# A change to a kernel

A Trainium2 kernel in raw Bass. Each change is traced through the code before it is run; then its result is given, and at the end why.

## The inputs

From the reference program:

~~~python
kernel_name = 'mk_prb_d2_jaxref_r8_2aea45'
~~~

The reference program's inputs, by name, type and shape:

~~~text
L0_attn_qkv: float32 [8, 256, 256]
L0_attn_in_proj: float32 [768, 256]
L0_attn_in_proj_bias: float32 [768]
L0_attn_out_w: float32 [256, 256]
L0_attn_out_b: float32 [256]
L0_attn_alibi_slopes: float32 [16]
L0_ffn_Wg: float32 [8, 256, 256]
L0_ffn_Wu: float32 [8, 256, 256]
L0_ffn_Wd: float32 [8, 256, 256]
L0_ffn_Wr: float32 [256, 8]
L0_ffn_temperature: float32 [1]
L1_attn_Wq: float32 [16, 256, 16]
L1_attn_bq: float32 [16, 16]
L1_attn_Wk: float32 [16, 256, 16]
L1_attn_bk: float32 [16, 16]
L1_attn_Wv: float32 [16, 256, 16]
L1_attn_bv: float32 [16, 16]
L1_attn_Wo: float32 [256, 256]
L1_attn_bo: float32 [256]
L1_ffn_W1: float32 [1024, 256]
L1_ffn_b1: float32 [1024]
L1_ffn_W2: float32 [256, 1024]
L1_ffn_b2: float32 [256]
~~~

## The kernel

This version passes the check below. Parts that the changes do not touch are left out, as marked.

~~~python
from contextlib import ExitStack
import numpy as np
import concourse.bass as bass
from concourse import mybir
F32 = mybir.dt.float32
F16 = mybir.dt.float16
BF16 = mybir.dt.bfloat16
I32 = mybir.dt.int32
ALU = mybir.AluOpType
ACT = mybir.ActivationFunctionType
AX = mybir.AxisListType
R_MAX = bass.bass_isa.ReduceOp.max
R_ADD = bass.bass_isa.ReduceOp.add
P = 128
B, S, D = 8, 256, 256
H, C = 16, 16
NT = S // P
NK = D // P
E, F = 8, 256
NF = F // P
HID = 1024
NH = HID // P
PAD = 32
G4 = P // PAD
VB = P + C
SPLITS = 6
KR = SPLITS * C
EPS = 1e-5
CLAMP = 1e-10
MASKED = -1e30
BIG = 3e38
WSCALE = 16.0
GOLD_C = 1.0 / np.e
GOLD_LO = 0.5 - np.log(4.0 / 3.0)
GOLD_HI = 0.5
QMAX = 7.0
ROUND = 1.5 * 2.0 ** 23
BANKED = {"tr0", "q0", "k0", "v0", "gate", "up", "down", "op0",
          "tr1", "w1", "q1", "k1", "v1", "w2", "op1"}
RING = 3
NORM_LAG, TURN_LAG, VALUE_LAG = 1, 3, 1
PROBS = 8
TURNED = 8
LAG = {"scalar": {"score": 4, "m1": 1, "up": 4, "q0": 1, "turn": 1, "up:1": 5, "value:1": 0, "turn:4": 0},
# ... lines 45 to 50 left out
    def head(s):
        if s <= last:
            out.append(("score", s, 0))
        if first <= s - NORM_LAG <= last:
            out.append(("norm", s - NORM_LAG, 0))
        t = s - TURN_LAG
        if first <= t <= last:
            out.append(("turn", t, 0))
        t -= VALUE_LAG
        if first <= t <= last and t % G4 == G4 - 1:
            out.append(("value", t // G4, 0))
# ... lines 62 to 67 left out
FIRST_ORDER = """
# ... lines 69 to 75 left out
STEADY_ORDER = """
# ... lines 77 to 81 left out
LAST_ORDER = """
# ... lines 83 to 87 left out
FINAL_ORDER = """
# ... lines 89 to 92 left out
def order_of(text, last):
    out = []
    for word in text.split():
        name, _, arg = word.lstrip("+").partition(":")
        if name.isdigit():
            out.append(int(name))
        else:
            out.append((name, int(arg or 0), int(word.startswith("+")) - int(name in BLOCK1)))
    return with_heads(out, last)
SPLIT = [("qk", 0), ("gu", 0), ("wd", 0), ("gu", 1), ("gu", 2), ("wd", 2), ("gu", 3), ("gu", 4), ("wd", 4), ("gu", 5),
         ("gu", 6), ("wd", 6), ("gu", 7), ("qk", 1)]
def uses(order):
    return sum(s[0] in BANKED for s in order)
ORDERS = {"first": order_of(FIRST_ORDER, 31), "steady": order_of(STEADY_ORDER, 31),
          "last": order_of(LAST_ORDER, 31), "final": order_of(FINAL_ORDER, 15)}
USES_STEADY = uses(ORDERS["steady"])
assert USES_STEADY % RING == 0
ROUNDS = USES_STEADY // RING
STEADY = B - 2
USES_BEFORE = {"first": 0, "steady": uses(ORDERS["first"]), "last": uses(ORDERS["first"]) + USES_STEADY * STEADY}
USES_BEFORE["final"] = USES_BEFORE["last"] + uses(ORDERS["last"])
PASS_OF = {"first": 0, "steady": 1, "last": B - 1, "final": B}
TERN_STEPS = 6
ACC_STEPS = E + 1
class Index:
    def __init__(self, reg, off):
        self.reg, self.off = reg, off
    def plus(self, d):
        return Index(self.reg, self.off + d)
    def at(self, per, extra=0):
        v = self.off * per + extra
        return v if self.reg is None else self.reg * per + v
class Stage:
    def __init__(self, kind, step, it):
        self.name, self.arg, d = step
        self.kind, self.it, self.n = kind, it, it.plus(d)
        self.bank = self.filled = self.before = self.place = None
def stages(kind, it, lag, users=None):
    if users is None:
        users = last_users(kind, it)
    out, place, after_down = [], 0, {}
    use = USES_BEFORE[kind]
    for step in ORDERS[kind]:
        st = Stage(kind, step, it)
        if st.name in BANKED:
# ... lines 138 to 143 left out
        if st.name in ("down", "op0"):
# ... lines 145 to 149 left out
    late = [i + lag.get(f"{st.name}:{st.arg}", lag.get(st.name, 0)) for i, st in enumerate(out)]
    return [out[i] for i in sorted(range(len(out)), key=lambda i: (late[i], i))]
def last_users(kind, it):
    users = [None] * RING
    if kind != "first":
        for st in stages("last" if kind == "final" else "steady", it.plus(-1), {}, [None] * RING):
            if st.bank is not None:
                users[st.bank] = st
    return users
def head_block(st):
    return {"first": 0, "final": 1}.get(st.kind, st.arg // H)
def set_block(st):
    return {"first": 0, "final": 1}.get(st.kind, st.arg // (H // G4))
def batch_of(st, block):
    return st.it if block == 0 else st.it.plus(-1)
def heads_before(st, extra=0):
    return st.it.at(2 * H, st.arg - H + extra)
def sets_before(st, extra=0):
    return st.it.at(2 * H // G4, st.arg - H // G4 + extra)
def at_before(st):
    return st.it.at(2 * NK, st.arg // 2 - NK)
def at_of_block(st, block):
    end = 2 * NK if (block == 1) != (st.kind in ("first", "final")) else NK
    return st.it.at(2 * NK, end - NK)
def ahead(n):
    return n.plus(1)
def wait(eng, sem, value):
    if not (isinstance(value, int) and value <= 0):
        eng.wait_ge(sem, value)
def settle(eng, passed):
    eng.sem_inc(passed, 1)
def run_passes(eng, do, before_block1, lag):
    for st in stages("first", Index(None, 0), lag):
        do(st)
    before_block1()
    with eng.Fori(0, STEADY) as j:
        for st in stages("steady", Index(j, 1), lag):
            do(st)
    for st in stages("last", Index(None, B - 1), lag):
        do(st)
    for st in stages("final", Index(None, B), lag):
        do(st)
def two_blocks(nc, x, wqk0, bqk0, wv0, vb0, wo0, ob0, slopes, wg, wu, wd, temp,
               wqk1, bqk1, wv1, vb1, wo1, ob1, w1t, b1c, w2t, b2, out):
    with ExitStack() as ctx:
        def sb(name, shape, dt=F32):
            return ctx.enter_context(nc.sbuf_tensor(name, shape, dt))
        def sem(name):
            return ctx.enter_context(nc.semaphore(name))
        score_ps = [ctx.enter_context(nc.psum_tensor(f"score_ps{i}", [P, 512], F32)) for i in range(2)]
        turn_ps = [ctx.enter_context(nc.psum_tensor(f"turn_ps{i}", [P, 512], F32)) for i in range(2)]
        value_ps = ctx.enter_context(nc.psum_tensor("value_ps", [P, 512], F32))
        gen_ps = [ctx.enter_context(nc.psum_tensor(f"gen_ps{i}", [P, 512], F32)) for i in range(RING)]
        gu_hi = sb("gu_hi", [P, E, 2, NK, F], F16)
        gu_lo = sb("gu_lo", [P, E, 2, NK, F], F16)
        wd_hi = sb("wd_hi", [P, E, NF, D], F16)
        wd_lo = sb("wd_lo", [P, E, NF, D], F16)
        qk_hi = [sb(f"qk_hi{l}", [P, NK, 2 * D], F16) for l in range(2)]
        qk_lo = [sb(f"qk_lo{l}", [P, NK, 2 * D], F16) for l in range(2)]
        wv_sb = [sb("wv0_sb", [P, NK, D + E]), sb("wv1_sb", [P, NK, D])]
        wo_sb = [sb(f"wo{l}_sb", [P, NK, D]) for l in range(2)]
        t1_sb = sb("t1_sb", [P, NK, HID], F16)
        t2_sb = sb("t2_sb", [P, NH, D], F16)
        bqk = [sb(f"bqk{l}", [P, 4]) for l in range(2)]
        vb = [sb(f"vb{l}_sb", [P, D]) for l in range(2)]
        ob = [sb(f"ob{l}_sb", [P, D]) for l in range(2)]
        b2_sb = sb("b2_sb", [P, D])
        b1_sb = sb("b1_sb", [P, NH])
        slope_sb = sb("slope_sb", [P, H])
        half_t = sb("half_t", [P, 1])
        minus_half = sb("minus_half", [P, NT])
        before = sb("before", [P, E, E])
        ident = sb("ident", [P, P])
# ... lines 223 to 227 left out
        stats = sb("stats", [P, NT, 6])
        mv = [sb(f"mv{l}", [P, NT, 2]) for l in range(2)]
        var = [sb(f"var{l}", [P, NT]) for l in range(2)]
        rstd = [sb(f"rstd{l}", [P, NT]) for l in range(2)]
        xt = sb("xt", [P, NK, S])
        xt_hi = sb("xt_hi", [P, NK, S], F16)
        xt_lo = sb("xt_lo", [P, NK, S], F16)
        xe_hi = sb("xe_hi", [P, NK, S], F16)
        xe_lo = sb("xe_lo", [P, NK, S], F16)
        rest = sb("rest", [P, 2, 2, S])
        parts = sb("parts", [P, 2, 3, 2, S], BF16)
        q_stack = [sb(f"q_stack{i}", [KR, H // 2, S], BF16) for i in range(2)]
        k_stack = [sb(f"k_stack{i}", [KR, H // 2, S], BF16) for i in range(2)]
        v_sb = [sb(f"v{l}_sb", [P, NT, H // G4, VB]) for l in range(2)]
        probs = sb("probs", [P, PROBS, 3 * P])
        nmax = sb("nmax", [P, PROBS, 2])
        esum = sb("esum", [P, PROBS, 2])
        rsum = sb("rsum", [P, PROBS, 2])
        pt = sb("pt", [P, 1 + 3 * TURNED, P])
        at = [sb(f"at{l}", [P, NK, S]) for l in range(2)]
        tanh_sb = sb("tanh_sb", [P, NF * S])
        gated = sb("gated", [P, NF * S])
        hid0 = sb("hid0", [P, 2, NF, S])
        h0_hi = sb("h0_hi", [P, 2, NF, S], F16)
        h0_lo = sb("h0_lo", [P, 2, NF, S], F16)
        hid1 = sb("hid1", [P, NH, S])
        h1_parts = sb("h1_parts", [P, 2, NH, S], F16)
        yx_sb = sb("yx_sb", [P, 2, NT, D])
        y_sb, x2_sb = yx_sb[:, 0], yx_sb[:, 1]
        r_tanh = sb("r_tanh", [P, NT, E])
        r_in = sb("r_in", [P, NT, E])
        r_zone = sb("r_zone", [P, NT, E])
        r_zone2 = sb("r_zone2", [P, NT, E])
        r_d = sb("r_d", [P, NT, E])
        r_dist = sb("r_dist", [P, NT, E])
        r_e1 = sb("r_e1", [P, NT, E])
        r_e2 = sb("r_e2", [P, NT, E])
# ... lines 265 to 286 left out
        scr = [[nc.dram_tensor(f"scr_{n}{l}", (SPLITS, C * H, S), BF16).ap() for n in "qk"] for l in range(2)]
        y_dram = nc.dram_tensor("y_dram", (B * NT, P, D), F32).ap()
        x2_dram = nc.dram_tensor("x2_dram", (B * NT, P, D), F32).ap()
# ... lines 290 to 332 left out
        s_xe = sem("s_xe")
        s_tg = sem("s_tg")
        s_ga = sem("s_ga")
        s_h0 = sem("s_h0")
        s_h0h = sem("s_h0h")
        s_h0l = sem("s_h0l")
        s_acc = sem("s_acc")
        s_h1 = sem("s_h1")
        s_h1h = sem("s_h1h")
        s_h1l = sem("s_h1l")
        s_y = sem("s_y")
        s_ym = sem("s_ym")
        s_x2 = sem("s_x2")
        s_sc = sem("s_sc")
        s_mx = sem("s_mx")
        s_ex = sem("s_ex")
        s_rz = sem("s_rz")
        s_nm = sem("s_nm")
        s_tn = sem("s_tn")
        s_ev = sem("s_ev")
        s_pv = sem("s_pv")
        s_at = sem("s_at")
        s_q = sem("s_q")
        s_qp = sem("s_qp")
        s_qa = sem("s_qa")
        s_qs = sem("s_qs")
        s_qo = sem("s_qo")
        RT = 25
        TERN = 10
        NC = 9
        POOL_IDENT, POOL_BEFORE, POOL_REL, POOL_PT = 2, 4, 7, 9
        SET_HALF, SET_BQ, SET_REL, SET_BIAS0 = 3, 5, 6, 6 + H
        def last_batch(n):
            return n.reg is None and n.off == B - 1
        def residual1(n):
            return xb[0] if last_batch(n) else xb[1]
        def split_parts(i):
            what, a = SPLIT[i]
            if what == "qk":
                return [w[a][:].rearrange("p k n -> p (k n)") for w in (qk_hi, qk_lo)]
            if what == "gu":
                return [w[:, a].rearrange("p m k f -> p (m k f)") for w in (gu_hi, gu_lo)]
            return [w[:, a:a + 2].rearrange("p e k d -> p (e k d)") for w in (wd_hi, wd_lo)]
# ... lines 376 to 391 left out
        def _(sp):
            def load_x(n):
                wait(sp, s_xl[0], n.at(1))
                if n.reg is not None:
                    settle(sp, s_sp)
                sp.dma_start(x0[:], x_tiles[:, bass.ds(n.at(NT), NT), :]).then_inc(s_x, 16)
# ... lines 398 to 411 left out
            def store_parts(l, n):
                wait(sp, s_pl[l], n.at(1, 1))
                flat = parts[:].rearrange("p a s m n -> p a s (m n)")
                for a, (lo, hi) in enumerate(((0, 3), (3, 5), (5, 6))):
                    sp.dma_start(scr[l][0][lo:hi].rearrange("s (p m) n -> p s (m n)", p=P),
                                 flat[:, 0, 0:hi - lo]).then_inc(s_scr[l], 16)
                    sp.dma_start(scr[l][1][lo:hi].rearrange("s (p m) n -> p s (m n)", p=P),
                                 flat[:, 1, a:a + 1].broadcast_to([P, hi - lo, 2 * S])).then_inc(s_scr[l], 16)
            def load_stack(l, n, it, u):
                wait(sp, s_scr[l], (n if l == 0 else ahead(n)).at(96, 96))
                if n.reg is not None:
                    settle(sp, s_sp)
                wait(sp, s_sc, it.at(2 * H, 8 * (u - 1) - H))
                half = slice(8 * (u % 2), 8 * (u % 2) + 8)
                for src, dst in zip(scr[l], (q_stack, k_stack)):
                    sp.dma_start(dst[u % 2][:], src.rearrange("s (c h) n -> (s c) h n", h=H)[:, half, :])\
                      .then_inc(s_stack[u % 2], 16)
            def do(st):
# ... lines 430 to 444 left out
                if name == "fetch":
                    sp.wait_ge(s_acc, NT * ACC_STEPS * B)
                    sp.wait_ge(s_yw, 16 * B)
                    sp.wait_ge(s_x2w, 16 * B)
# ... lines 449 to 455 left out
                if name == "w2" and st.arg == NT - 1 and st.kind != "final":
                    wait(sp, s_y, ahead(n).at(NT, NT))
                    if n.reg is not None:
                        settle(sp, s_sp)
                    sp.dma_start(y_tiles[:, bass.ds(n.at(NT), NT), :], y_sb).then_inc(s_yw, 16)
                if name == "op1" and st.arg == NT - 1:
                    wait(sp, s_x2, ahead(n).at(NT, NT))
                    if st.kind == "final":
                        sp.dma_start(out_tiles[:, NT * (B - 1):NT * B, :], x2_sb).then_inc(s_out, 16)
# ... lines 465 to 492 left out
        def _(pool):
            pool.memset(ident[:], 0.0).then_inc(s_pool, 1)
            pool.wait_ge(s_pool, 1)
            pool.affine_select(out=ident[:], in_=ident[:], compare_op=ALU.not_equal, fill=1.0, base=0,
# ... lines 497 to 506 left out
            pool.memset(minus_half[:], -0.5).then_inc(s_pool, 1)
            pool.memset(pt[:, 0], CLAMP).then_inc(s_pool, 1)
            pool.wait_ge(s_pool, POOL_PT)
            def load_weights():
                for l, w in enumerate((wo0, wo1)):
                    for r in range(2):
                        for j in range(G4):
                            row = PAD * j + C * r
                            pool.dma_start(wo_sb[l][row:row + C, :, :],
                                           w.rearrange("(g r j c) d -> r j c g d", r=2, j=G4, c=C)[r, j]).then_inc(s_wo, 16)
                pool.dma_start(w1_raw.rearrange("p (k n) -> p k n", k=NK),
                               w1t.rearrange("(k p) n -> p k n", p=P)).then_inc(s_w1, 16)
                pool.dma_start(w2_raw.rearrange("p (a n) -> p a n", a=NH),
                               w2t.rearrange("(a p) n -> p a n", p=P)).then_inc(s_w1, 16)
            def do(st):
                n, name = st.n, st.name
                if name in ("ln0a", "ln1a"):
# ... lines 524 to 527 left out
                    if l == 0:
                        wait(pool, s_x, n.at(16, 16))
                        wait(pool, s_acc, n.at(NT * ACC_STEPS, NT - NT * ACC_STEPS))
                    else:
                        wait(pool, s_acc, n.at(NT * ACC_STEPS, NT * ACC_STEPS))
                        if not last_batch(n):
                            wait(pool, s_x2, ahead(n).at(NT))
                    for t in range(NT):
                        pool.tensor_tensor(total[:, t], src[:, t], ob[l][:], ALU.add).then_inc(s_xb[l], 1)
                    wait(pool, s_st[l], n.at(5, 5))
                    pool.tensor_tensor(rstd[l][:], var[l][:], minus_half[:], ALU.pow).then_inc(s_rstd[l], 1)
# ... lines 539 to 581 left out
        def _(act):
            for l, bias in enumerate((ob0, ob1)):
                act.dma_start(ob[l][:], bias.partition_broadcast(P)).then_inc(s_ob, 16)
            small = [(bqk[0][:], bqk0), (half_t[:], temp.partition_broadcast(P)), (vb[0][:], vb0.partition_broadcast(P)),
                     (slope_sb[:], slopes.partition_broadcast(P)), (bqk[1][:], bqk1), (vb[1][:], vb1.partition_broadcast(P)),
# ... lines 587 to 592 left out
            def do(st):
                n, name, b = st.n, st.name, st.bank
                g = gen_ps[b] if b is not None else None
                if name == "split":
                    i = st.arg
                    act.wait_ge(s_raw[i % 2], 16 * sum(2 if what == "gu" else 1 for what, _ in SPLIT[i % 2:i + 1:2]))
                    act.activation(split_parts(i)[0], raw[i % 2], ACT.Copy, scale=WSCALE).then_inc(s_hi, 1)
                if name in ("tr0", "tr1"):
                    l = int(name[2])
                    wait(act, full[b], st.filled)
                    wait(act, s_xe, n.at(2) if l == 0 else n.at(2, 2 if last_batch(n) else 4))
                    act.activation(xt[:].rearrange("p k s -> p (k s)"), g[:, :], ACT.Copy).then_inc(s_xh[l], 1)
                    act.activation(xt_hi[:].rearrange("p k s -> p (k s)"), g[:, :], ACT.Copy).then_inc(s_xh[l], 1)
                if name in ("q0", "k0", "q1", "k1"):
                    l, a = int(name[1]), "qk".index(name[0])
                    if n.reg is None and n.off == 0 and l == 0 and a == 0:
                        act.wait_ge(s_set, SET_BQ)
                    if a == 0:
# ... lines 611 to 613 left out
                        else:
                            wait(act, s_scr[1], ahead(n).at(96))
                            wait(act, s_scr[0], 96 * B if last_batch(n) else n.at(96, 192))
                    wait(act, full[b], st.filled)
                    scale = (float(C) ** -0.5 if a == 0 else 1.0) / WSCALE
                    for m in range(2):
                        act.activation(rest[:, a, m], g[:, S * m:S * m + S], ACT.Identity, scale=scale,
                                       bias=bqk[l][:, 2 * a + m:2 * a + m + 1]).then_inc(s_ph[l], 1)
                    wait(act, s_ph[l], n.at(6, 3 * a + 2))
                    act.activation(parts[:, a, 0], rest[:, a], ACT.Copy).then_inc(s_ph[l], 1)
                if name in ("m0", "m1"):
                    l = int(name[1])
                    wait(act, s_pr[l], n.at(1, 1))
                    act.activation(parts[:, :, 1], rest[:], ACT.Copy).then_inc(s_pm[l], 1)
                if name == "v0":
                    t = st.arg
# ... lines 630 to 643 left out
                if name == "up":
                    wait(act, s_h0, n.at(E, st.arg + 1))
                    wait(act, s_acc, n.at(NT * ACC_STEPS, NT * st.place))
                    act.activation(h0_hi[:, st.arg % 2], hid0[:, st.arg % 2], ACT.Copy).then_inc(s_h0h, 1)
                if name == "w1":
                    if st.arg == 0:
                        wait(act, s_h1l, ahead(n).at(NH // 2))
                    wait(act, full[b], st.filled)
                    for j in range(2):
                        a = 2 * st.arg + j
                        act.activation(hid1[:, a], g[:, S * j:S * j + S], ACT.Gelu,
                                       bias=b1_sb[:, a:a + 1], scale=alpha[:, 0:1]).then_inc(s_h1, 1)
                if name == "h1":
                    a = 2 * st.arg
                    if a == 0:
                        wait(act, s_y, ahead(n).at(NT))
                    wait(act, s_h1, n.at(NH, a + 2))
                    act.activation(h1_parts[:, 0, a:a + 2], hid1[:, a:a + 2], ACT.Copy).then_inc(s_h1h, 1)
                if name == "score":
                    s = st.arg
                    k = s % PROBS
                    wait(act, s_mx, heads_before(st, 1))
                    for lo, hi, j in ((0, S, 0), (S, S + P, 1)):
                        last = act.activation(probs[:, k, lo:hi], probs[:, k, lo:hi], ACT.Exp, scale=-1.0,
                                              bias=nmax[:, k, j:j + 1], accum_out=esum[:, k, j:j + 1])
                    last.then_inc(s_ex, 1)
                if name == "turn":
                    s = st.arg
                    wait(act, s_tn, heads_before(st, 1))
                    wait(act, s_pv, st.it.at(2 * H // G4, s // G4 - H // G4 - 1))
                    slot = 1 + 3 * (s % TURNED)
                    act.activation(pt[:, slot:slot + 3].rearrange("p t q -> p (t q)"), turn_ps[s % 2][:, 0:3 * P],
                                   ACT.Copy).then_inc(s_ev, 1)
                if name == "value" and st.arg % 2 == 1:
                    l = set_block(st)
                    g = st.arg // 2 % NK
                    wait(act, s_pv, sets_before(st, 1))
                    if g == 0:
                        nb = batch_of(st, l)
                        wait(act, *((s_acc, nb.at(NT * ACC_STEPS)) if l == 0 else (s_x2, ahead(nb).at(NT))))
                    act.activation(at[l][:, g], value_ps[:, 0:S], ACT.Copy).then_inc(s_at, 1)
                if name == "quant":
                    if st.arg == 0:
                        act.wait_ge(s_q, 3)
                        act.wait_ge(s_fin, 32)
                    y = y_all[:, NT * st.arg:NT * st.arg + NT, :] if st.arg < B - 1 else y_sb
                    act.activation(y, y, ACT.Copy, scale=yred[:, 3:4], bias=ROUND).then_inc(s_qa, 1)
            def before_block1():
                act.wait_ge(s_t, 2 * TERN)
                act.wait_ge(s_v1z, 1)
            run_passes(act, do, before_block1, LAG["scalar"])
        @block.tensor
        def _(pe):
            def take(st):
                if st.before is not None:
                    wait(pe, *read_by(st.before))
                return gen_ps[st.bank]
            def do(st):
                n, name = st.n, st.name
                first = n.reg is None and n.off == 0
                if name in ("tr0", "tr1"):
                    l = int(name[2])
# ... lines 706 to 775 left out
                if name == "w2":
                    if st.arg == 0:
                        wait(pe, s_h1l, ahead(n).at(NH // 2, NH // 2))
                    g = take(st)
                    terms = [(i, a) for i in range(2) for a in range(NH)]
# ... lines 781 to 784 left out
                if name in ("op0", "op1"):
                    l = int(name[2])
                    if first and l == 0:
                        pe.wait_ge(s_wo, 16 * 4 * G4)
                    wait(pe, s_at, at_of_block(st, l))
                    g = take(st)
                    for t in (range(NT) if l == 0 else [st.arg]):
                        o = g[:, D * t:D * t + D] if l == 0 else g[:, 0:D]
                        for q in range(NK):
                            last = pe.matmul(o, at[l][:, q, P * t:P * t + P], wo_sb[l][:, q, :],
                                             start=(q == 0), stop=(q == NK - 1))
                    last.then_inc(full[st.bank], 1)
                if name == "score":
                    s = st.arg
                    u, hh = s // 8, s % 8
                    if hh == 0:
                        wait(pe, s_stack[u % 2], st.it.at(64, 32 * (u // 2)))
                    wait(pe, s_mx, heads_before(st, -1))
                    g, q, k = score_ps[s % 2], q_stack[u % 2], k_stack[u % 2]
                    pe.matmul(g[:, 0:S], q[:, hh, P:S], k[:, hh, :], start=True, stop=True)
                    pe.matmul(g[:, S:S + P], q[:, hh, 0:P], k[:, hh, 0:P], start=True, stop=True).then_inc(s_sc, 1)
                if name == "turn":
                    s = st.arg
                    wait(pe, s_nm, heads_before(st, 1))
                    wait(pe, s_ev, heads_before(st, -1))
                    g, p = turn_ps[s % 2], probs[:, s % PROBS]
                    pe.transpose(g[:, 0:P], p[:, P:S], ident[:])
                    pe.transpose(g[:, P:2 * P], p[:, S:S + P], ident[:])
                    pe.transpose(g[:, 2 * P:3 * P], p[:, 0:P], ident[:]).then_inc(s_tn, 1)
                if name == "value":
                    l = set_block(st)
                    nb = batch_of(st, l)
                    b, r = st.arg % G4, st.arg % 2
                    if b == 0:
                        wait(pe, s_v[l], (nb if l == 0 else ahead(nb)).at(NT, NT))
                        if st.kind == "first":
                            pe.wait_ge(s_pool, POOL_PT)
                    wait(pe, s_ev, st.it.at(2 * H, G4 * (st.arg + 1) - H))
                    if r == 0:
                        wait(pe, s_at, at_before(st))
                    for t in range(NT):
                        for j in range(G4):
                            slot = 1 + 3 * ((G4 * st.arg + j) % TURNED)
                            first_col = VB * b + PAD * j - C * r
                            v = v_sb[l][:, t].rearrange("p b c -> p (b c)")[:, first_col:first_col + PAD]
                            lo, seen = (0, pt[:, slot + 1:slot + 3]) if t == 0 else \
                                (0, pt[:, 0:slot + 1:slot]) if l == 0 else (P, pt[:, slot])
                            last = pe.matmul(value_ps[PAD * j:PAD * j + PAD, lo:S], v, seen,
                                             start=(t == 0 and r == 0), stop=(t == 1 and r == 1))
                    last.then_inc(s_pv, 1)
            def before_block1():
                pe.wait_ge(s_lo, len(SPLIT))
                pe.wait_ge(s_t, 2 * TERN)
                pe.wait_ge(s_c, 16 * NC)
                pe.wait_ge(s_acc, NT * ACC_STEPS)
                pe.wait_ge(s_v[0], 2 * NT)
            run_passes(pe, do, before_block1, {})
        @block.vector
        def _(dve):
            def do(st):
                n, name, b = st.n, st.name, st.bank
                g = gen_ps[b] if b is not None else None
                if name == "setup" and st.arg == 0:
                    dve.memset(v_sb[0][:], 0.0).then_inc(s_set, 1)
                if name == "setup" and st.arg == 2:
                    dve.wait_ge(s_c, 16 * NC)
                    dve.reciprocal(half_t[:], half_t[:]).then_inc(s_set, 1)
                    dve.wait_ge(s_set, 2)
                    dve.tensor_scalar(half_t[:], half_t[:], 0.5, None, ALU.mult).then_inc(s_set, 1)
                    dve.tensor_scalar(bqk[0][:, 0:2], bqk[0][:, 0:2], float(C) ** -0.5, None, ALU.mult)\
                       .then_inc(s_set, 1)
# ... lines 856 to 864 left out
                if name == "split":
                    i = st.arg
                    dve.wait_ge(s_hi, i + 1)
                    hi, lo = split_parts(i)
                    dve.scalar_tensor_tensor(lo, raw[i % 2], WSCALE, hi, ALU.mult, ALU.subtract).then_inc(s_lo, 1)
                if name == "tern":
                    i, step = st.arg // TERN_STEPS, st.arg % TERN_STEPS
# ... lines 872 to 874 left out
                    if step == 0:
                        dve.wait_ge(s_w1, 32)
                        dve.tensor_reduce(t_max[:, i:i + 1], w, AX.X, ALU.max, apply_absolute_value=True).then_inc(s_t, 1)
                    if step == 1:
                        dve.wait_ge(s_tp, 2 * i + 1)
                        dve.tensor_scalar(t_delta[:, i, 0:1], t_amax[:, i:i + 1], 0.05, None, ALU.mult).then_inc(s_t, 1)
                        dve.tensor_scalar(t_delta[:, i, 1:2], t_amax[:, i:i + 1], -0.05, None, ALU.mult).then_inc(s_t, 1)
                        dve.wait_ge(s_t, t0 + 3)
                        dve.tensor_scalar(t, w, t_delta[:, i, 1:2], None, ALU.is_lt).then_inc(s_t, 1)
# ... lines 884 to 886 left out
                    if step == 3:
                        dve.wait_ge(s_t, t0 + 5)
                        dve.tensor_tensor_reduce(out=w, in0=w, in1=t, scale=1.0, scalar=0.0, op0=ALU.mult, op1=ALU.add,
                                                 accum_out=t_sum[:, i, 0:1]).then_inc(s_t, 1)
                    if step == 4:
                        dve.wait_ge(s_t, t0 + 6)
                        dve.tensor_tensor_reduce(out=w, in0=t, in1=t, scale=1.0, scalar=0.0, op0=ALU.mult, op1=ALU.add,
                                                 accum_out=t_sum[:, i, 1:2]).then_inc(s_t, 1)
                    if step == 5:
                        dve.wait_ge(s_tp, 2 * i + 2)
                        dve.tensor_scalar(t_tot[:, i, 1:2], t_tot[:, i, 1:2], 1.0, None, ALU.max).then_inc(s_t, 1)
                        dve.wait_ge(s_t, t0 + 8)
                        dve.reciprocal(t_tot[:, i, 1:2], t_tot[:, i, 1:2]).then_inc(s_t, 1)
                        dve.wait_ge(s_t, t0 + 9)
                        dve.tensor_tensor(alpha[:, i:i + 1], t_tot[:, i, 0:1], t_tot[:, i, 1:2], ALU.mult).then_inc(s_t, 1)
                if name in ("ln0a", "ln1a"):
                    l = int(name[2])
                    if l == 0:
                        wait(dve, s_x, n.at(16, 16))
                    else:
                        wait(dve, s_acc, n.at(NT * ACC_STEPS, NT * ACC_STEPS))
                    src = (x0, acc)[l]
                    for t in range(NT):
# ... lines 910 to 917 left out
                if name in ("ln0b", "ln1b"):
# ... lines 919 to 922 left out
                    for t in range(NT):
                        dve.tensor_scalar(src[:, t], src[:, t], mv[l][:, t, 0:1], rstd[l][:, t:t + 1],
                                          ALU.subtract, ALU.mult).then_inc(s_xn[l], 1)
                if name in ("tr0", "tr1"):
                    l = int(name[2])
# ... lines 928 to 938 left out
                if name in ("v0", "v1"):
                    l = int(name[1])
                    for t in ([st.arg] if l == 0 else range(NT)):
# ... lines 942 to 945 left out
                        if t == 0:
                            if l == 0:
                                wait(dve, s_pv, n.at(8, -8) if n.reg is not None or n.off > 1 else 4 * n.off)
                            else:
                                wait(dve, s_pv, n.at(8, 4))
                        o = g[:, 0:D] if l == 0 else g[:, D * t:D * t + D]
                        four = dict(j=G4, c=C)
# ... lines 953 to 956 left out
                    def zone(ins):
                        ins.then_inc(s_rt, 1)
# ... lines 959 to 967 left out
                if name == "rt2":
                    per_token = [P, NT, E]
                    pairs = [P, NT, E, E]
                    def route(k, ins):
                        ins.then_inc(s_rt, 1)
                    def after(k):
                        wait(dve, s_rt, n.at(RT, 5 + k))
# ... lines 975 to 1016 left out
                    dve.scalar_tensor_tensor(w8[:], r_w[:], 1.0 / WSCALE, r_s[:, 0].broadcast_to(per_token),
                                             ALU.mult, ALU.mult).then_inc(s_w8, 1)
                if name == "gate":
                    wait(dve, s_tg, n.at(E, st.arg + 1))
                    dve.scalar_tensor_tensor(gated[:], tanh_sb[:], 1.0, g[:, :], ALU.add, ALU.mult).then_inc(s_ga, 1)
                if name == "up":
                    wait(dve, full[b], st.filled)
                    wait(dve, s_ga, n.at(E, st.arg + 1))
                    wait(dve, s_h0l, n.at(E, st.arg - 1))
                    dve.scalar_tensor_tensor(hid0[:, st.arg % 2].rearrange("p f s -> p (f s)"), gated[:],
                                             0.5 / (WSCALE * WSCALE), g[:, :], ALU.mult, ALU.mult).then_inc(s_h0, 1)
                if name == "down":
                    e = st.arg
                    wait(dve, full[b], st.filled)
                    if st.place == 0:
                        wait(dve, s_w8, n.at(1, 1))
                        wait(dve, s_xb[0], n.at(NT, NT))
                    wait(dve, s_acc, n.at(NT * ACC_STEPS, NT * st.place))
                    for t in range(NT):
                        dve.scalar_tensor_tensor(acc[:, t], g[:, D * t:D * t + D], w8[:, t, e:e + 1],
                                                 (xb[0] if st.place == 0 else acc)[:, t], ALU.mult, ALU.add)\
                           .then_inc(s_acc, 1)
                if name == "op0":
                    wait(dve, full[b], st.filled)
                    wait(dve, s_acc, n.at(NT * ACC_STEPS, NT * st.place))
                    for t in range(NT):
                        dve.tensor_tensor(acc[:, t], g[:, D * t:D * t + D], acc[:, t], ALU.add).then_inc(s_acc, 1)
                if name == "w2":
                    t = st.arg
                    wait(dve, full[b], st.filled)
                    if t == 0:
                        wait(dve, s_yw, ahead(n).at(16))
                    dve.scalar_tensor_tensor(y_sb[:, t], g[:, 0:D], alpha[:, 1:2], b2_sb[:], ALU.mult, ALU.add)\
                       .then_inc(s_y, 1)
                    wait(dve, s_y, ahead(n).at(NT, t + 1))
                    dve.tensor_reduce(ymax[:, bass.ds(n.at(NT, t), 1)], y_sb[:, t], AX.X, ALU.max,
                                      apply_absolute_value=True).then_inc(s_ym, 1)
                if name == "op1":
                    t = st.arg
                    wait(dve, full[b], st.filled)
                    if t == 0:
                        wait(dve, s_xb[1], n.at(NT, NT))
                        wait(dve, s_x2w, ahead(n).at(16))
                    if st.kind == "final":
                        dve.wait_ge(s_qo, B)
                    rest_of_sum = y_sb if st.kind == "final" else residual1(n)
                    dve.tensor_tensor(x2_sb[:, t], g[:, 0:D], rest_of_sum[:, t], ALU.add).then_inc(s_x2, 1)
                if name == "score":
                    s, l = st.arg, head_block(st)
                    k, g = s % PROBS, score_ps[s % 2]
                    wait(dve, s_sc, heads_before(st, 1))
                    if st.kind == "steady":
                        settle(dve, s_dve)
                    if st.kind == "first":
                        dve.wait_ge(s_set, SET_BIAS0)
                    bias = bias0[:, s % H] if l == 0 else bias1[:]
                    for lo, hi, blo, j in ((0, S, 0, 0), (S, S + P, P, 1)):
                        last = dve.tensor_tensor_reduce(out=probs[:, k, lo:hi], in0=g[:, lo:hi], in1=bias[:, blo:S],
                                                        scale=-1.0, scalar=BIG, op0=ALU.add, op1=ALU.min,
                                                        accum_out=nmax[:, k, j:j + 1])
                    last.then_inc(s_mx, 1)
                if name == "norm":
                    s, l = st.arg, head_block(st)
                    k = s % PROBS
                    wait(dve, s_ex, heads_before(st, 1))
                    dve.reciprocal(rsum[:, k], esum[:, k]).then_inc(s_rz, 1)
                    wait(dve, s_rz, heads_before(st, 1))
                    for lo, hi, j in ((0, S, 0), (S, S + P, 1)):
                        clamp = (CLAMP, ALU.mult, ALU.max) if l == 0 else (None, ALU.mult)
                        last = dve.tensor_scalar(probs[:, k, lo:hi], probs[:, k, lo:hi], rsum[:, k, j:j + 1], *clamp)
                    last.then_inc(s_nm, 1)
                if name == "qmax":
                    dve.wait_ge(s_ym, B * NT)
                    dve.tensor_reduce(yred[:, 0:1], ymax[:], AX.X, ALU.max).then_inc(s_q, 1)
                    dve.wait_ge(s_qp, 1)
                    dve.tensor_scalar(yred[:, 2:3], yred[:, 1:2], 1.0 / QMAX, 1e-8, ALU.mult, ALU.add).then_inc(s_q, 1)
                    dve.wait_ge(s_q, 2)
                    dve.reciprocal(yred[:, 3:4], yred[:, 2:3]).then_inc(s_q, 1)
                if name == "quant":
                    c = st.arg
                    y = y_all[:, NT * c:NT * c + NT, :] if c < B - 1 else y_sb
                    dve.wait_ge(s_qa, c + 1)
                    dve.tensor_scalar(y, y, ROUND + QMAX, ROUND - QMAX, ALU.min, ALU.max).then_inc(s_q, 1)
                    dve.wait_ge(s_q, 4 + c)
                    dve.tensor_scalar(y, y, ROUND, yred[:, 2:3], ALU.subtract, ALU.mult).then_inc(s_qs, 1)
            def before_block1():
                dve.wait_ge(s_v1z, 1)
                for counts in (s_v[1], s_y, s_x2):
                    dve.sem_inc(counts, NT)
            run_passes(dve, do, before_block1, LAG["vector"])
def kernel(L0_attn_qkv, L0_attn_in_proj, L0_attn_in_proj_bias, L0_attn_out_w, L0_attn_out_b, L0_attn_alibi_slopes,
# ... lines 1108 to 1111 left out
    def by_channel(w):
        w = w.reshape(-1, H, C).transpose(0, 2, 1)
        return w.reshape(-1, P, 2).transpose(0, 2, 1).reshape(-1, H * C)
    def columns(q, k):
        return np.concatenate([by_channel(q.reshape(1, -1)), by_channel(k.reshape(1, -1))], 1).reshape(4, P).T
# ... lines 1117 to 1126 left out
        "ob0": a["L0_attn_out_b"],
        "slopes": a["L0_attn_alibi_slopes"],
        "wg": a["L0_ffn_Wg"],
        "wu": a["L0_ffn_Wu"],
        "wd": a["L0_ffn_Wd"],
        "temp": a["L0_ffn_temperature"],
        "wqk1": np.concatenate([by_channel(heads["q"]), by_channel(heads["k"])], 1),
        "bqk1": columns(a["L1_attn_bq"], a["L1_attn_bk"]),
        "wv1": heads["v"],
        "vb1": a["L1_attn_bv"].reshape(-1),
        "wo1": a["L1_attn_Wo"],
        "ob1": a["L1_attn_bo"],
        "w1t": a["L1_ffn_W1"].T,
        "b1c": a["L1_ffn_b1"].reshape(NH, P).T,
        "w2t": a["L1_ffn_W2"].T,
        "b2": a["L1_ffn_b2"],
    }
    arrays = {k: np.ascontiguousarray(v) for k, v in arrays.items()}
    nc = bacc.Bacc("TRN2", target_bir_lowering=False, num_devices=1)
    args = [nc.dram_tensor("in_" + k, v.shape, mybir.dt.from_np(v.dtype), kind="ExternalInput").ap() for k, v in arrays.items()]
    out = nc.dram_tensor("out_dram", (B, S, D), F32, kind="ExternalOutput").ap()
    two_blocks(nc, *args, out)
    r = run_bass_kernel_spmd(nc, [{"in_" + k: v for k, v in arrays.items()}], core_ids=[0])
    return r.results[0]["out_dram"]
~~~

## The check

Each version is built for the chip and then run in the instruction-level simulator with its race detector on. The run must end, and the outputs must be finite and agree with the reference within bounds. A version can fail by a data race, a semaphore race, a deadlock, NaN or inf, wrong values, a read of memory that it has not written, or a refusal by the build. The simulator fills memory that was never written with NaN and refuses most reads of bytes that still belong to an earlier tile.

## Change 1, to the kernel above

~~~diff
--- before.py
+++ after.py
@@ -166,6 +166,12 @@
     return st.it.at(2 * H, st.arg - H + extra)
 def sets_before(st, extra=0):
     return st.it.at(2 * H // G4, st.arg - H // G4 + extra)
+def clamped_before(st, extra=0):
+    return st.it.at(H, st.arg % H + extra)
+def units_before(st, extra=0):
+    return batch_of(st, 1).at(2, st.arg % H // 8 + extra)
+def unit_of_set(st):
+    return batch_of(st, 1).at(2, st.arg // 2 % NK + 1)
 def at_before(st):
     return st.it.at(2 * NK, st.arg // 2 - NK)
 def at_of_block(st, block):
@@ -197,7 +203,8 @@
         def sem(name):
             return ctx.enter_context(nc.semaphore(name))
         score_ps = [ctx.enter_context(nc.psum_tensor(f"score_ps{i}", [P, 512], F32)) for i in range(2)]
-        turn_ps = [ctx.enter_context(nc.psum_tensor(f"turn_ps{i}", [P, 512], F32)) for i in range(2)]
+        turns = ctx.enter_context(nc.psum_tensor("turn_ps", [P, 2, 512], F32))
+        turn_ps = [turns[:, i] for i in range(2)]
         value_ps = ctx.enter_context(nc.psum_tensor("value_ps", [P, 512], F32))
         gen_ps = [ctx.enter_context(nc.psum_tensor(f"gen_ps{i}", [P, 512], F32)) for i in range(RING)]
         gu_hi = sb("gu_hi", [P, E, 2, NK, F], F16)
@@ -243,6 +250,9 @@
         nmax = sb("nmax", [P, PROBS, 2])
         esum = sb("esum", [P, PROBS, 2])
         rsum = sb("rsum", [P, PROBS, 2])
+        esum1 = sb("esum1", [P, 2, NT, H // 2])
+        rsum1 = sb("rsum1", [P, NT, H // 2, C])
+        rows1 = sb("rows1", [P, NT, P])
         pt = sb("pt", [P, 1 + 3 * TURNED, P])
         at = [sb(f"at{l}", [P, NK, S]) for l in range(2)]
         tanh_sb = sb("tanh_sb", [P, NF * S])
@@ -348,6 +358,9 @@
         s_ex = sem("s_ex")
         s_rz = sem("s_rz")
         s_nm = sem("s_nm")
+        s_rr = sem("s_rr")
+        s_rt1 = sem("s_rt1")
+        s_rw = sem("s_rw")
         s_tn = sem("s_tn")
         s_ev = sem("s_ev")
         s_pv = sem("s_pv")
@@ -664,8 +677,11 @@
                     k = s % PROBS
                     wait(act, s_mx, heads_before(st, 1))
                     for lo, hi, j in ((0, S, 0), (S, S + P, 1)):
+                        row = 2 * (s % G4) + s // G4 % 2
+                        total = esum[:, k, j:j + 1] if head_block(st) == 0 else \
+                            esum1[:, s % H // 8, 1 - j, row:row + 1]
                         last = act.activation(probs[:, k, lo:hi], probs[:, k, lo:hi], ACT.Exp, scale=-1.0,
-                                              bias=nmax[:, k, j:j + 1], accum_out=esum[:, k, j:j + 1])
+                                              bias=nmax[:, k, j:j + 1], accum_out=total)
                     last.then_inc(s_ex, 1)
                 if name == "turn":
                     s = st.arg
@@ -674,14 +690,16 @@
                     slot = 1 + 3 * (s % TURNED)
                     act.activation(pt[:, slot:slot + 3].rearrange("p t q -> p (t q)"), turn_ps[s % 2][:, 0:3 * P],
                                    ACT.Copy).then_inc(s_ev, 1)
-                if name == "value" and st.arg % 2 == 1:
-                    l = set_block(st)
+                if name == "value" and st.arg % 2 == 1 and set_block(st) == 1:
+                    wait(act, s_rt1, unit_of_set(st))
+                    wait(act, s_at, at_before(st))
+                    act.activation(rows1[:], turns[:, :, 3 * P:4 * P], ACT.Copy).then_inc(s_rw, 1)
+                if name == "value" and st.arg % 2 == 1 and set_block(st) == 0:
                     g = st.arg // 2 % NK
                     wait(act, s_pv, sets_before(st, 1))
                     if g == 0:
-                        nb = batch_of(st, l)
-                        wait(act, *((s_acc, nb.at(NT * ACC_STEPS)) if l == 0 else (s_x2, ahead(nb).at(NT))))
-                    act.activation(at[l][:, g], value_ps[:, 0:S], ACT.Copy).then_inc(s_at, 1)
+                        wait(act, s_acc, st.it.at(NT * ACC_STEPS))
+                    act.activation(at[0][:, g], value_ps[:, 0:S], ACT.Copy).then_inc(s_at, 1)
                 if name == "quant":
                     if st.arg == 0:
                         act.wait_ge(s_q, 3)
@@ -805,7 +823,7 @@
                     pe.matmul(g[:, S:S + P], q[:, hh, 0:P], k[:, hh, 0:P], start=True, stop=True).then_inc(s_sc, 1)
                 if name == "turn":
                     s = st.arg
-                    wait(pe, s_nm, heads_before(st, 1))
+                    wait(pe, *((s_nm, clamped_before(st, 1)) if head_block(st) == 0 else (s_ex, heads_before(st, 1))))
                     wait(pe, s_ev, heads_before(st, -1))
                     g, p = turn_ps[s % 2], probs[:, s % PROBS]
                     pe.transpose(g[:, 0:P], p[:, P:S], ident[:])
@@ -822,6 +840,12 @@
                     wait(pe, s_ev, st.it.at(2 * H, G4 * (st.arg + 1) - H))
                     if r == 0:
                         wait(pe, s_at, at_before(st))
+                    if l == 1 and r == 1:
+                        wait(pe, s_rr, unit_of_set(st))
+                        for t in range(NT):
+                            last = pe.transpose(turn_ps[t][:, 3 * P:4 * P],
+                                                rsum1[:, t].rearrange("p h c -> p (h c)"), ident[:])
+                        last.then_inc(s_rt1, 1)
                     for t in range(NT):
                         for j in range(G4):
                             slot = 1 + 3 * ((G4 * st.arg + j) % TURNED)
@@ -1075,16 +1099,30 @@
                                                         scale=-1.0, scalar=BIG, op0=ALU.add, op1=ALU.min,
                                                         accum_out=nmax[:, k, j:j + 1])
                     last.then_inc(s_mx, 1)
-                if name == "norm":
-                    s, l = st.arg, head_block(st)
+                if name == "norm" and head_block(st) == 0:
+                    s = st.arg
                     k = s % PROBS
                     wait(dve, s_ex, heads_before(st, 1))
                     dve.reciprocal(rsum[:, k], esum[:, k]).then_inc(s_rz, 1)
-                    wait(dve, s_rz, heads_before(st, 1))
+                    wait(dve, s_rz, clamped_before(st, 1))
                     for lo, hi, j in ((0, S, 0), (S, S + P, 1)):
-                        clamp = (CLAMP, ALU.mult, ALU.max) if l == 0 else (None, ALU.mult)
-                        last = dve.tensor_scalar(probs[:, k, lo:hi], probs[:, k, lo:hi], rsum[:, k, j:j + 1], *clamp)
+                        last = dve.tensor_scalar(probs[:, k, lo:hi], probs[:, k, lo:hi], rsum[:, k, j:j + 1], CLAMP,
+                                                 ALU.mult, ALU.max)
                     last.then_inc(s_nm, 1)
+                if name == "norm" and head_block(st) == 1 and st.arg % 8 == 7:
+                    wait(dve, s_ex, heads_before(st, 1))
+                    wait(dve, s_pv, st.it.at(2 * H // G4, (st.arg - 7) // G4 - H // G4))
+                    dve.reciprocal(rsum1[:].rearrange("p t h c -> p (t h) c"),
+                                   esum1[:, st.arg % H // 8].rearrange("p t h -> p (t h)").unsqueeze(2)
+                                   .broadcast_to([P, NT * H // 2, C])).then_inc(s_rr, 1)
+                if name == "value" and st.arg % 2 == 1 and set_block(st) == 1:
+                    g = st.arg // 2 % NK
+                    wait(dve, s_pv, sets_before(st, 1))
+                    if g == 0:
+                        wait(dve, s_x2, ahead(batch_of(st, 1)).at(NT))
+                    wait(dve, s_rw, unit_of_set(st))
+                    dve.tensor_tensor(at[1][:, g], value_ps[:, 0:S], rows1[:].rearrange("p t q -> p (t q)"), ALU.mult)\
+                       .then_inc(s_at, 1)
                 if name == "qmax":
                     dve.wait_ge(s_ym, B * NT)
                     dve.tensor_reduce(yred[:, 0:1], ymax[:], AX.X, ALU.max).then_inc(s_q, 1)
@@ -1142,7 +1180,7 @@
         "b2": a["L1_ffn_b2"],
     }
     arrays = {k: np.ascontiguousarray(v) for k, v in arrays.items()}
-    nc = bacc.Bacc("TRN2", target_bir_lowering=False, num_devices=1)
+    nc = bacc.Bacc("TRN2", target_bir_lowering=False, num_devices=1, dynamic_dma_scratch_size=8192)
     args = [nc.dram_tensor("in_" + k, v.shape, mybir.dt.from_np(v.dtype), kind="ExternalInput").ap() for k, v in arrays.items()]
     out = nc.dram_tensor("out_dram", (B, S, D), F32, kind="ExternalOutput").ap()
     two_blocks(nc, *args, out)
~~~

### Trace

1. The diff, in order.
- Helpers `clamped_before`, `units_before` (never called) and `unit_of_set`: semaphore arithmetic.
- `turns` [P,2,512] replaces two turn tensors; `turn_ps[i]` are its views, one 2 KiB bank each.
- SBUF `esum1`, `rsum1`, `rows1`; semaphores `s_rr`, `s_rt1`, `s_rw`.
- ACT score: block 1 sums go to `esum1`.
- ACT value: block 1 copies `rows1` from both turn banks; block 0 still writes `at[0]`.
- PE turn: waits `s_nm` (block 0) or `s_ex` (block 1).
- PE value: two new transposes of `rsum1` into columns 384:512 of both turn banks.
- DVE: norm only in block 0; one reciprocal per eight heads in block 1; `at[1]` product.
- Build: DMA scratch set to 8192.

2. Space. PSUM: 2 score, 2 turn, 1 value and 3 gen make 8 banks, as before. SBUF grows by 128 + 1024 + 1024 = 2176 bytes per partition, while the scratch is set to 8192. The Trainium skill gives 16 KiB per partition for that scratch, so the net demand falls. Whether the Pool loads fit the smaller ring is not shown by printed lines.

3. Head counts. `heads_before` is `it.at(32, arg-16)`. The pass "first" (`it`=0) gives positive counts for heads 16..31, all block 0. `clamped_before(st,1)` gives 1..16 there; steady `it`=1, heads 0..15, gives 17..32; `it`=7 ends at 128. DVE increments `s_nm` and `s_rz` once per block 0 head, 8×16 = 128. These agree.

4. Unit counts. Steady `it`=1 has batch 0 in block 1: set 5 gives 5//2%2+1 = 1, set 7 gives 2. Final `it`=8 has batch 7: set 1 gives 15, set 3 gives 16. `s_rr`, `s_rt1` and `s_rw` rise once per unit, twice per batch. The norm guard `st.arg % 8 == 7` selects heads 23, 31 (steady) and 7, 15 (final). Agreement again.

5. Layout. `row = 2*(s%G4) + s//G4%2`: head 16 gives 0, head 20 gives 1, head 23 gives 7. After replication by C, row r16..r16+15 lands at partitions 32j+16r+c, where `value_ps[PAD*j...]` puts that head. Chunk j=0 holds queries P:S, and `1 - j` stores it at t=1; the score matmul `q[:, hh, P:S]` confirms this. All 16 entries of a unit are written by heads 16..23 before the reciprocal, which waits `s_ex` for head 23. Dropping the division before the value matmul is linear, and block 1 had no clamp. Values are right.

6. Are reused buffers guarded? `rsum1`: norm 23 waits `s_pv` at 8·it, norm 31 at 8·it+2, which covers sets 3 and 5 and hence the transposes reading it. `rows1`: ACT waits `s_at` `at_before`, raised by the DVE product that last read it. `probs`: PE turn s-8 precedes PE score s, and DVE waits `s_sc`. `value_ps`: PE's even set waits `s_at`. All are closed by those waits.

7. `s_at` is now raised by ACT and DVE. Can the increments swap? PE set 4 waits `s_at` 4·it, so ACT's pair of sets 2,3 is counted before sets 4,5 raise `s_pv`, which DVE needs. Before the next pass's set 0, `at_before` likewise demands DVE's last pair. A chain orders them.

8. Operand rules. The DVE product has one PSUM input and one SBUF input; the ACT copy reads PSUM across two banks, which the Trainium skill (Advanced Engine Details and Errata) allows for one instruction. The reciprocal reads a step-0 view in SBUF. None of these is illegal.

9. Does DVE waiting on PE and ACT close a cycle? DVE value 5 waits `s_pv` and `s_rw`; PE value 5 needs DVE's norm 23, issued in step 24, before value 5 in step 27. ACT needs earlier DVE scores. The vector lags are left out, so this cannot be finished, but no printed line makes a cycle.

10. The new transposes share banks with the head transposes. Which other accesses are open at that moment? In `head(s)`, `turn` t=s-3 is appended, then `value` for t-1. At s=27, t=24: PE issues turn 24 into `turn_ps[0]` columns 0:384, then value 5 (heads 20..23, r=1), with lag `{}` on PE. Value 5 waits `s_ev` at `G4*(st.arg+1) - H`, i.e. 32·it+8, which counts evacuations through head 23 only. Its `s_rr` wait concerns DVE's reciprocal of head 23's unit, which says nothing of head 24.

11. ACT's turn 24 waits `s_tn`, satisfied once PE's turn 24 completes, and reads `turn_ps[0][:, 0:3*P]`. PE's next instruction is `pe.transpose(turn_ps[0][:, 3*P:4*P], ...)`. Is anything between them? `s_at` is only waited for with r==0, and set 5 has r=1. So PE may write bank 0 while ACT reads bank 0, all partitions. The PSUM page states that a TensorE write and a ScalarE read in one bank and quadrant collide even at disjoint columns, and that guarding must be by bank.

12. The second overlap lies just after. ACT's `rows1` copy reads columns 384:512 of both banks after `s_rt1`. PE turn 25, at step 28, waits `s_ex` and `s_ev` through head 23, then writes bank 1; no wait names `s_rw`. So PE may write bank 1 under the ACT copy. Final set 1 has the same shape with turns 8 and 9. Set 7 has no following turn 32, so it escapes the first overlap.

13. Before the change, each turn bank alternated strictly: PE waited `s_ev` two heads back, ACT waited `s_tn`. The bytes stay disjoint, so a detector counting only bytes would let steps 11 and 12 through; that is the main uncertainty. Counts, layout and buffer reuse hold. The fault met first is the PE write against the ACT read of turn bank 0 at value 5, with nothing ordering the two: forecast, a PSUM bank conflict.

Verdict before the run: it fails with a data race (chance of passing: 42 in 100).

### Result

The version failed with a data race.

~~~text
PsumBankConflict: PSUM bank conflict (core 0): PE WRITE(turn_ps) and the earlier Activation READ(turn_ps) both use PSUM bank 2, partitions 0-31, and nothing orders them: the earlier instruction is Activation instruction #243 and engine PE is only synchronized with Activation instructions through #240.
Prior Instruction I-1164 : ACT Activation wait:S[s_pv]>=R[Activation_tmp_774] out=[dt.float32@pt_set+128:[[3200, 128], [1, 384]]] in=[dt.float32@turn_ps_set:[[1024, 128], [1, 384]], 0, 1, 0] func=ActivationFunctionType.Copy  update:S[s_ev]++1
Current Instruction I-3149 :  PE Matmult wait:S[s_rr]>=R[PE_tmp_2330] out=[dt.float32@turn_ps_set+384:[[1024, 128], [1, 128]]] in=[dt.float32@ident_set:[[128, 128], [1, 128]], dt.float32@rsum1_set:[[256, 128], [1, 128]]] start_tensor_calc=True stop_tensor_calc=True is_transpose=True tile_size=(128, 128) tile_position=(0, 0) 
~~~

## Trying a fix

Step 11 found this: PE instruction I-3149 writes turn bank 0 from column 384 while Activation I-1164 may still read columns 0:384. Value 5 must wait for the evacuation of head 24. Step 12's overlap, turn 25 against the rows1 copy, needs a wait on s_rw.

~~~diff
--- before.py
+++ after.py
@@ -826,4 +826,6 @@
                     wait(pe, *((s_nm, clamped_before(st, 1)) if head_block(st) == 0 else (s_ex, heads_before(st, 1))))
                     wait(pe, s_ev, heads_before(st, -1))
+                    if head_block(st) == 1 and s % H == 9:
+                        wait(pe, s_rw, units_before(st))
                     g, p = turn_ps[s % 2], probs[:, s % PROBS]
                     pe.transpose(g[:, 0:P], p[:, P:S], ident[:])
@@ -842,4 +844,5 @@
                         wait(pe, s_at, at_before(st))
                     if l == 1 and r == 1:
+                        wait(pe, s_ev, st.it.at(2 * H, G4 * (st.arg + 1) - H + 1 - st.arg // 2 % NK))
                         wait(pe, s_rr, unit_of_set(st))
                         for t in range(NT):
~~~

Head 24 (final: 8) is evacuated before value 5 (1) transposes, and turn 25 (9) follows the rows1 copy. Sets 7 and 3 have no later turn in their pass, and op1 waits for the product that follows the copy. ACT places turn 24 before value 5, so neither wait needs later PE work. The left-out vector lags and orders are the remaining risk of deadlock or of another hidden conflict. Chance of passing: 86 in 100.

The patched version passed the check.

The pass confirms that the two waits order the accesses in both turn banks and that neither closes a cycle, which settles the forecast's doubt about the left-out vector lags; the patched version was not run on a chip. The patch cures the fault. It gives up PE running value 5 beside the evacuation of head 24, and turn 25 beside the `rows1` copy. The second wait was not tested alone. The printed places need no other mend.

## Why change 1 failed

The deciding rule is in the PSUM page of the Trainium skill: engines are to be ordered by bank and quadrant, even at disjoint columns. A TensorE write against a ScalarE read there raises `PSUM_COLLISION` and can return wrong data, so an overlap harms a chip too (not run).

Before the change, only the head transposes wrote a turn bank, and their `s_ev` wait covered the head two back, the latest one read from that bank.

The trace in hindsight. The forecast was right, and steps 10 and 11 decided it. The result settles step 13's doubt about a checker that counts only bytes: it counts banks. Step 12's second overlap was not reported, because the run stopped earlier; the patch closes it in the same try, so no run showed it alone. Step 9 rested on left-out lags and stayed open; the patched version keeps every wait of the change, adds two and completes, so no cycle stands there. Step 2's ring size was also unproved from the printed lines; the patched version keeps 8192 and passes.

To carry over. When a new TensorE write is placed in spare columns of a PSUM bank already in use, list every other engine that may still read or write the same quadrants of that bank at that point and find the wait that covers its latest access; disjoint columns do not separate engines. Do the same for each new read, and for the next access by another engine after it.
